# A change to a kernel

A Trainium2 kernel in raw Bass. Each change is traced through the code before it is run; then its result is given, and at the end why.

## The inputs

The reference program's inputs, by name, type and shape:

~~~text
L0_attn_a_x: float32 [8, 256, 256]
L0_attn_a_q_a_w: float32 [192, 256]
L0_attn_a_q_b_w: float32 [2048, 192]
L0_attn_a_kv_a_w: float32 [128, 256]
L0_attn_a_kv_b_w: float32 [3072, 64]
L0_attn_a_o_w: float32 [256, 2048]
L0_attn_b_wq: float32 [256, 16, 128]
L0_attn_b_wk: float32 [256, 16, 128]
L0_attn_b_wv: float32 [256, 16, 128]
L0_attn_b_wo: float32 [16, 128, 256]
L0_ffn_Wg: float32 [8, 256, 256]
L0_ffn_Wu: float32 [8, 256, 256]
L0_ffn_Wd: float32 [8, 256, 256]
L0_ffn_Wr: float32 [256, 8]
L0_ffn_temperature: float32 [1]
~~~

## The kernel

This version passes the check below. Parts that the changes do not touch are left out, as marked.

~~~python
from contextlib import ExitStack
import concourse.bass as bass
from concourse import mybir
import numpy as np
ALU = mybir.AluOpType
ACT = mybir.ActivationFunctionType
AX = mybir.AxisListType.X
F32 = mybir.dt.float32
F32R = mybir.dt.float32r
P = 128
B, T, D = 8, 256, 256
N = B * T
NT = N // P
KD = D // P
G = 512
NG = N // G
TG = G // P
# ... lines 18 to 20 left out
QR, KVR, ROT, NOPE, VD = 192, 64, 64, 64, 128
E, F = 8, 256
# ... lines 23 to 26 left out
A_PASS, A_K, A_ROT, A_V, A_O = 0, 256, 320, 576, 704
A_COLS = 1216
C_COSA, C_SINA, C_COSB, C_SINB, C_IDENT, C_MASK = 0, 256, 512, 768, 1024, 1152
# ... lines 30 to 34 left out
def norm_signals(nc, ctx, c, name):
    sem = lambda n: ctx.enter_context(nc.semaphore(f"{name}_{n}"))
    v = Core()
    v.moments, v.meanvar, v.shifted, v.rstd, v.normed = c.moments, c.meanvar, c.shifted, c.rstd, c.normed
    v.stats_done, v.var_done, v.rstd_done = sem("stats_done"), sem("var_done"), sem("rstd_done")
    v.normed_done, v.turned, v.hi_done, v.lo_done = sem("normed_done"), sem("turned"), sem("hi_done"), sem("lo_done")
    return v
def norm_stats(nc, c, v, dve, s):
    for i in range(TG):
        nc.vector.bn_stats(v.moments[:, i, :], c.x[:, s * TG + i, :]).then_inc(v.stats_done, 1)
    dve.wait_ge(v.stats_done, (2 * s + 1) * TG)
    for i in range(TG):
        nc.vector.bn_aggr(v.meanvar[:, s % 2, i, :], v.moments[:, i, :]).then_inc(v.stats_done, 1)
    dve.wait_ge(v.stats_done, (2 * s + 2) * TG)
    nc.vector.tensor_scalar(v.shifted[:, s % 2], v.meanvar[:, s % 2, :, 1], EPS, None, ALU.add).then_inc(v.var_done, 1)
# ... lines 50 to 56 left out
        ins = nc.vector.tensor_scalar(v.normed[:, i, :], c.x[:, s * TG + i, :], v.meanvar[:, s % 2, i, 0:1], v.rstd[:, s % 2, i:i + 1], ALU.subtract, ALU.mult)
# ... lines 58 to 65 left out
def norm_hi(nc, c, v, act, s, banks):
    for k in range(KD):
        act.wait_ge(v.turned, KD * s + k + 1)
        nc.scalar.copy(c.xh[:, k, s * G:(s + 1) * G], banks[k]).then_inc(v.hi_done, 1)
def norm_lo(nc, c, v, dve, s, banks):
    for k in range(KD):
        dve.wait_ge(v.hi_done, KD * s + k + 1)
        g = slice(s * G, (s + 1) * G)
        nc.vector.tensor_tensor(c.xl[:, k, g], banks[k], c.xh[:, k, g].bitcast(F32), ALU.subtract).then_inc(v.lo_done, 1)
# ... lines 75 to 79 left out
def opening(nc, c, name, a, x, const, small, temperature, order, weights, stage, stage_in):
    with ExitStack() as ctx:
        sem = lambda n: ctx.enter_context(nc.semaphore(f"{name}_{n}"))
        sb = lambda n, s, d=F32: ctx.enter_context(nc.sbuf_tensor(f"{name}_{n}", s, d))
        small_in = sb("small_in", [P, KD, S_COLS])
        swapped = sb("swapped", [P, 2, G])
        x_in = [sem(f"x_in_{s}") for s in range(NG)]
        const_in, small_read, others_in, small_hi, small_lo = sem("const_in"), sem("small_read"), sem("others_in"), sem("small_hi"), sem("small_lo")
        half_set, wr_zero = sem("half_set"), sem("wr_zero")
        q1_ready, q2_ready, keys_ready = sem("q1_ready"), sem("q2_ready"), sem("keys_ready")
# ... lines 90 to 100 stand in the diff
        def _(sp):
            tiles = lambda s: slice(s * TG, (s + 1) * TG)
            rows = x.rearrange("(t p) d -> p t d", p=P)
            sp.dma_start(c.x[:, tiles(0), :], rows[:, tiles(0), :]).then_inc(x_in[0], 16)
            sp.dma_start(c.const[:], const).then_inc(const_in, 16)
            sp.dma_start(c.x[:, tiles(1), :], rows[:, tiles(1), :]).then_inc(x_in[1], 16)
            sp.dma_start(small_in[:], small).then_inc(small_read, 16)
            for s in range(2, NG):
                sp.dma_start(c.x[:, tiles(s), :], rows[:, tiles(s), :]).then_inc(x_in[s], 16)
            sp.dma_start(c.order[:], order.to_broadcast([P, E])).then_inc(others_in, 16)
            sp.dma_start(c.temperature[:], temperature.to_broadcast([P, 1])).then_inc(others_in, 16)
            sp.dma_start(stage[:], weights[0]).then_inc(stage_in, 16)
        @block.tensor
        def _(pe):
# ... lines 115 to 118 left out
            def project(s, parts):
                pe.wait_ge(norm.lo_done, KD * (s + 1))
                if s == 0:
                    pe.wait_ge(small_lo, 1)
                for m, out, read, count, ready in ((0, Q1, q1_lo, s, q1_ready), (1, Q2, q2_lo, s, q2_ready), (2, KEYS(s), swap_done, s - 1, keys_ready))[parts]:
                    after(pe, read, count)
                    col = slice(m * P, (m + 1) * P)
                    for k in range(KD):
                        ins = matmul3(nc, out, (c.sh[:, k, col], c.sl[:, k, col]), (c.xh[:, k, slot(s)], c.xl[:, k, slot(s)]), k == 0, k == KD - 1)
# ... lines 128 to 151 stand in the diff
            def split_small():
                act.wait_ge(small_read, 16)
# ... lines 154 to 164 stand in the diff
            def keys_values(s):
# ... lines 166 to 183 stand in the diff
            def stats(s):
                dve.wait_ge(x_in[s], 16)
                norm_stats(nc, c, norm, dve, s)
            def split_small():
                dve.wait_ge(small_hi, 1)
                nc.vector.tensor_tensor(c.sl[:], small_in[:, :, 0:S_WR], c.sh[:].bitcast(F32), ALU.subtract)
                nc.vector.tensor_tensor(c.wr[:, :, E:2 * E], small_in[:, :, S_WR:S_WR + E], c.wr[:, :, 0:E].bitcast(F32), ALU.subtract).then_inc(small_lo, 1)
            def queries(s):
                dve.wait_ge(q1_hi, s + 1)
                nc.vector.tensor_tensor(a.q1l[:, slot(s)], Q1, a.q1h[:, slot(s)].bitcast(F32), ALU.subtract).then_inc(q1_lo, 1)
                dve.wait_ge(q2_hi, s + 1)
# ... lines 195 to 200 stand in the diff
            norm_rows(nc, c, norm, dve, 0)
            stats(1)
            norm_lo(nc, c, norm, dve, 0, norm_banks)
            split_small()
            norm_rows(nc, c, norm, dve, 1)
# ... lines 206 to 221 stand in the diff
        def _(pool):
            def rotate(s):
                pool.wait_ge(swap_done, s + 1)
                after(pool, keys_lo, s - 1)
                rows = swapped[64:128, s % 2, :]
                times_table(nc.gpsimd, c, rows, rows, ROT_ROWS, C_SINA).then_inc(sin_done, 1)
# ... lines 228 to 233 stand in the diff
            for s in range(NG):
                if s + 2 < NG:
                    norm_rstd(nc, c, norm, pool, s + 2)
# ... lines 237 to 242 stand in the diff
def every_fourth(keys):
    return keys.rearrange("p (t i b) -> p t b i", i=32, b=4)
def in_fours(keys):
    return keys.rearrange("p (t b i) -> p t b i", i=32, b=4)
def keys_lo_parts(engine, c, a, slot):
    return engine.tensor_tensor(in_fours(a.kl[:, slot]), every_fourth(a.keys[:, slot]), in_fours(a.kh[:, slot].bitcast(F32)), ALU.subtract)
def fold_product(nc, bank, stage, h):
    r = slice(64 * h, 64 * h + 64)
    for m in range(2):
        ins = nc.tensor.matmul(bank[:, m * KVR:(m + 1) * KVR], stage[r, A_PASS + m * P:A_PASS + (m + 1) * P], stage[r, A_K:A_K + KVR], start=True, stop=True)
    return ins
# ... lines 254 to 256 left out
def fold_upper(nc, bank, stage, wh, h):
    for upper, source in fold_parts(bank, stage, wh, h):
        ins = nc.scalar.copy(upper, source)
    return ins
def fold_lower(nc, bank, stage, wh, wl, h):
    for (upper, source), (lower, _) in zip(fold_parts(bank, stage, wh, h), fold_parts(bank, stage, wl, h)):
        ins = nc.vector.tensor_tensor(lower, source, upper.bitcast(F32), ALU.subtract)
    return ins
# ... lines 265 to 267 left out
ALL_ROWS, ROT_ROWS = slice(0, P), slice(64, P)
# ... lines 269 to 272 left out
def swap_a(nc, src, swapped):
    nc.scalar.copy(swapped[64:96], src[96:128])
    return nc.scalar.copy(swapped[96:128], src[64:96])
def swap_b(nc, src, swapped):
    nc.scalar.copy(swapped[0:64], src[64:128])
    return nc.scalar.copy(swapped[64:128], src[0:64])
def times_table(engine, c, out, src, rows, col):
    return engine.tensor_tensor(by_batch(out), by_batch(src), table(c, rows, col), ALU.mult)
def after(engine, semaphore, count):
    if not isinstance(count, int) or count > 0:
        engine.wait_ge(semaphore, count)
PAIRS = 4
# ... lines 285 to 290 stand in the diff
    with ExitStack() as ctx:
# ... lines 292 to 301 stand in the diff
        mh, ml = sb("mh", [P, 2, G], F32R), sb("ml", [P, 2, G], F32R)
# ... lines 303 to 311 stand in the diff
        out_ready, out_added = sem("out_ready"), sem("out_added")
        S = lambda j: c.ps[:, j % 2, :]
        INVERSE = c.ps[:, 2, :]
        PROJ = lambda h: c.ps[:, 3 + h, :]
        MIX = c.ps[:, 5, :]
        OUT = lambda i: c.ps[:, 7 - i, :]
        FOLD = lambda it: OUT(1) if it == 1 else INVERSE
        slot_no = lambda it, s: it * NG + s
        pair_no = lambda it, s, j: (it * NG + s) * PAIRS + j
        batch_head = lambda j: (j // 2, j % 2)
        exists = lambda n, j, by: PAIRS * n + j + by < PAIRS * SLOTS
        at = lambda n: (n // NG, n % NG)
        pair_at = lambda n, j, by: moved(*at(n), j, by)
# ... lines 325 to 331 stand in the diff
        block = ctx.enter_context(nc.Block())
        @block.sync
        def _(sp):
            def load(it):
                sp.wait_ge(wo_ready, it)
                after(sp, fold_rest, it - 1)
                sp.dma_start(stage[:], weights[it]).then_inc(stage_in, 16)
# ... lines 339 to 352 left out
        def _(pe):
            def fold_query(it, n):
                pe.wait_ge(stage_in, 16 * (it + 1))
                after(pe, spread_done, n)
                fold_product(nc, FOLD(it)[:, 0:P], stage, 0).then_inc(fold_ready, 1)
# ... lines 358 to 381 stand in the diff
                if b == 0:
                    pe.wait_ge(q_lo, 2 * slot_no(it, s) + h + 1)
                after(pe, exp_done, g - 1)
                keys = slice(s * G + b * T, s * G + (b + 1) * T)
                for q in range(2):
                    rows = slice(b * T + q * P, b * T + (q + 1) * P)
                    ins = matmul3(nc, S(j)[:, q * T:(q + 1) * T], (qh[:, s % 2, h, rows], ql[:, s % 2, h, rows]), (a.kh[:, keys], a.kl[:, keys]), True, True)
                ins.then_inc(scores_ready, 1)
            def turn_inverse(n):
# ... lines 391 to 393 left out
                if fold_after(n):
                    pe.wait_ge(fold_lo, fold_after(n))
                if s == 1 and it + 1 < HP:
                    pe.wait_ge(wo_lo, it + 2)
# ... lines 398 to 411 left out
            def output(n, i, bank=None):
                (it, s), half = at(n), n // NG % 2
                if i == 0:
                    pe.wait_ge(mix_lo, n + 1)
                    if s == 0:
                        pe.wait_ge(wo_lo, it + 1)
                if bank is None:
                    bank = OUT(i)
# ... lines 420 to 426 left out
            def step(n, j):
# ... lines 428 to 438 left out
                if j == 0 and s == 1 and it + 1 < HP:
                    pe.wait_ge(spread_done, n)
                    fold_output(it + 1, INVERSE)
                if j == 2:
                    mix(n, 0)
                    mix(n, 1)
                    turn_inverse(n)
                if n == SLOTS - 1 and j == 0:
# ... lines 447 to 457 stand in the diff
                project(2, h)
            for j in range(2, PAIRS):
                scores(0, 0, j)
            fold_query(1, 0)
# ... lines 462 to 472 left out
        def _(act):
            def fold_query(it):
                act.wait_ge(fold_ready, 2 * it)
                for h in range(2):
                    ins = fold_upper(nc, FOLD(it)[:, h * P:(h + 1) * P], stage, wh[:, it % 2], h)
                ins.then_inc(fold_hi, 1)
            def fold_output(it, bank):
                act.wait_ge(wo_ready, it + 1)
                nc.scalar.copy(woh[:, it % 2, :], bank[:, 0:D]).then_inc(wo_hi, 1)
            def swap(n, h):
                act.wait_ge(rope_read, 2 * n + h + 1)
                after(act, rotated, 0 if n == 1 else 2 * n + h - 1)
                swap_a(nc, first_bank(n, h), swapped_of(n, h)).then_inc(swap_done, 1)
            def queries_hi(n, h):
                act.wait_ge(rotated, 2 * n + h + 1)
                after(act, scores_ready, PAIRS * (n - 2) + h + 3)
                nc.scalar.copy(qh[:, n % 2, h, :], raw_of(n, h)).then_inc(q_hi, 1)
            def exps(it, s, j):
                n, (b, h) = slot_no(it, s), batch_head(j)
                act.wait_ge(maxed, pair_no(it, s, j) + 1)
                after(act, squares_done, pair_no(it, s, j) - PAIRS + 1)
                after(act, inv_done, n - 1)
                for q in range(2):
                    ins = nc.scalar.activation(probs[:, j, q, :], S(j)[:, q * T:(q + 1) * T], ACT.Exp, bias=negmax[:, j, q:q + 1], accum_out=total[:, s % 2, 2 * b + q, h:h + 1])
                ins.then_inc(exp_done, 1)
            def take_inverse(n):
                act.wait_ge(inverse_ready, n + 1)
                after(act, mixed_done, n)
                nc.scalar.copy(spread[:], INVERSE).then_inc(spread_done, 1)
            def mixed_hi(n):
                act.wait_ge(mixed_done, n + 1)
                after(act, out_ready, 2 * (n - 1))
                nc.scalar.copy(mh[:, n % 2, :], mixed[:]).then_inc(mix_hi, 1)
            def step(n, j):
# ... lines 507 to 509 left out
                if exists(n, j, LEAD):
                    exps(*pair_at(n, j, LEAD))
                if j == 0 and n >= 1:
                    mixed_hi(n - 1)
                if j < 2 and n + 3 < SLOTS:
                    swap(n + 3, j)
                if j == 1 and fold_after(n):
                    fold_query(fold_after(n))
                if j == 1 and s == 1 and it + 1 < HP:
                    fold_output(it + 1, INVERSE)
                if j >= 2 and n + 3 < SLOTS:
# ... lines 521 to 542 stand in the diff
            exps(0, 1, 1)
            for n in range(SLOTS):
                for j in range(PAIRS):
                    step(n, j)
            mixed_hi(SLOTS - 1)
# ... lines 548 to 550 left out
        def _(dve):
            def fold_query(it):
                dve.wait_ge(fold_hi, it)
                for h in range(2):
                    (upper, source), _ = fold_parts(FOLD(it)[:, h * P:(h + 1) * P], stage, wh[:, it % 2], h)
                    ins = nc.vector.tensor_tensor(wl[:, it % 2, :, h, 0:KVR], source, upper.bitcast(F32), ALU.subtract)
                ins.then_inc(fold_lo, 1)
            def fold_output(it, bank):
                dve.wait_ge(wo_hi, it + 1)
                nc.vector.tensor_tensor(wol[:, it % 2, :], bank[:, 0:D], woh[:, it % 2, :].bitcast(F32), ALU.subtract).then_inc(wo_lo, 1)
            def rope(n, h):
                m = 2 * n + h
                dve.wait_ge(proj_ready, m + 1)
                after(dve, q_lo, 0 if n < 2 else h + 1 if n == 2 else m - 1)
                times_table(nc.vector, c, raw_of(n, h), first_bank(n, h), ALL_ROWS, C_COSA).then_inc(rope_read, 1)
            def sines(n, h):
# ... lines 567 to 575 stand in the diff
            def turn_squares(it, s, j):
                n = slot_no(it, s)
                dve.wait_ge(exp_done, pair_no(it, s, j) + 1)
                after(dve, landed[n % 2], LANDED * (n // 2))
                nc.vector.transpose(out=squares[n % 2][:, :, :, j, :], in_=probs[:, j].rearrange("p q (k b i) -> p b (q k) i", k=2, b=4)).then_inc(squares_done, 1)
# ... lines 581 to 589 left out
            def add_out(n, i, bank=None):
                dve.wait_ge(out_ready, 2 * n + i + 1)
                t = n % NG * TG + 2 * i
                nc.vector.tensor_tensor(c.x[:, t:t + 2, :], (OUT(i) if bank is None else bank).rearrange("p (t d) -> p t d", d=D), c.x[:, t:t + 2, :], ALU.add).then_inc(out_added, 1)
# ... lines 594 to 596 left out
            def step(n, j):
# ... lines 598 to 609 left out
                if j < 2 and n + 3 < SLOTS:
                    rope(n + 3, j)
                if j == 2 and n + 3 < SLOTS:
                    sines(n + 3, 1)
# ... lines 614 to 616 left out
                    invert(n + 1)
                if last and s >= 2 and j == 2:
                    normalise_stats(s - 2)
                if last and s >= 2 and j == 3:
# ... lines 621 to 646 stand in the diff
            turn_squares(0, 0, 2)
            turn_squares(0, 0, 3)
            invert(0)
            row_max(0, 1, 1)
            dve.wait_ge(q_lo, 4)
            turn_squares(0, 1, 0)
# ... lines 653 to 666 left out
        def _(pool):
            def rotate(n, h):
                rows, other = raw_of(n, h)[64:128], swapped_of(n, h)[64:128]
                if n < 3:
                    pool.wait_ge(sin_done, 2 * n + h + 1)
                elif h == 1:
                    pool.wait_ge(sin_done, n + 4)
                else:
                    pool.wait_ge(swap_done, 2 * n + h + 1)
                    times_table(nc.gpsimd, c, other, other, ROT_ROWS, C_SINA).then_inc(side_done, 1)
                    pool.wait_ge(side_done, n - 2)
                pool.wait_ge(rope_read, 2 * n + h + 1)
                nc.gpsimd.tensor_tensor(rows, rows, other, ALU.add).then_inc(rotated, 1)
                pool.wait_ge(rotated, 2 * n + h + 1)
            def queries_lo(n, h):
                pool.wait_ge(q_hi, 2 * n + h + 1)
                if n == 1 and h == 0:
                    pool.wait_ge(q_lo, 2)
                nc.gpsimd.tensor_tensor(ql[:, n % 2, h, :], raw_of(n, h), qh[:, n % 2, h, :].bitcast(F32), ALU.subtract).then_inc(q_lo, 1)
                pool.wait_ge(q_lo, 2 * n + h + 1)
            def widen(n):
                pool.wait_ge(inv_done, n + 1)
                after(pool, inverse_ready, n)
                nc.gpsimd.tensor_copy(wide[:], inv[:].unsqueeze(3).to_broadcast([P, TG, 2, KVR])).then_inc(wide_done, 1)
                pool.wait_ge(wide_done, n + 1)
            def mixed_lo(n):
                pool.wait_ge(mix_hi, n + 1)
                nc.gpsimd.tensor_tensor(ml[:, n % 2, :], mixed[:], mh[:, n % 2, :].bitcast(F32), ALU.subtract).then_inc(mix_lo, 1)
                pool.wait_ge(mix_lo, n + 1)
            def fold_rest_parts(it):
                pool.wait_ge(fold_hi, it)
# ... lines 698 to 706 stand in the diff
                rotate(2, h)
            for h in range(2):
                queries_lo(2, h)
            fold_rest_parts(1)
# ... lines 711 to 732 left out
def first_weights_b(nc, b):
    def upper(act):
        act.wait_ge(b.stage_in, 16)
        for part in PARTS_B:
            nc.scalar.copy(flat_b(b.wh[:, 0, part]), flat_b(b.stage[:, part])).then_inc(b.w_hi, 1)
        act.wait_ge(b.wo_in, 16)
        nc.scalar.copy(b.woh[:, 0], b.wo_stage[:]).then_inc(b.wo_hi, 1)
    def lower(dve):
        for i, part in enumerate(PARTS_B):
            dve.wait_ge(b.w_hi, i + 1)
            nc.vector.tensor_tensor(flat_b(b.wl[:, 0, part]), flat_b(b.stage[:, part]), flat_b(b.wh[:, 0, part]).bitcast(F32), ALU.subtract).then_inc(b.w_lo, 1)
        dve.wait_ge(b.wo_hi, 1)
        nc.vector.tensor_tensor(b.wol[:, 0], b.wo_stage[:], b.woh[:, 0].bitcast(F32), ALU.subtract).then_inc(b.wo_lo, 1)
    return upper, lower
def first_projections_b(nc, c, b, pe, norm):
    pe.wait_ge(b.w_lo, 1)
    pe.wait_ge(norm.lo_done, KD)
    for i, bank in enumerate(first_banks_b(c)):
# ... lines 751 to 753 left out
        ins.then_inc(b.proj_ready, 1)
def attention_b(nc, c, name, b, w_qkv, w_out, stage, wo_stage, stage_in, wo_in, own_norm, norm, ahead):
    W, SQ, LEAD = T + P, 32, 7
    LANDED = 4 * 16
    with ExitStack() as ctx:
        sem = lambda n: ctx.enter_context(nc.semaphore(f"{name}_{n}"))
        sb = lambda n, s, d=F32: ctx.enter_context(nc.sbuf_tensor(f"{name}_{n}", s, d))
        wh, wl, woh, wol = b.wh, b.wl, b.woh, b.wol
        qk = sb("qk", [P, 2, 4, G])
        swapped = sb("swapped", [P, 2, G])
        values = sb("values", [P, 2, TG, 2 * P])
# ... lines 765 to 769 left out
        w_hi, w_lo, wo_hi, wo_lo, proj_ready = b.w_hi, b.w_lo, b.wo_hi, b.wo_lo, b.proj_ready
        rope_read, rotated, values_done = sem("rope_read"), sem("rotated"), sem("values_done")
        scores_ready, maxed, exp_done, inv_done = sem("scores_ready"), sem("maxed"), sem("exp_done"), sem("inv_done")
        squares_done, landed = sem("squares_done"), [sem("landed_even"), sem("landed_odd")]
        pv_done, mix_hi, mix_lo = sem("pv_done"), sem("mix_hi"), sem("mix_lo")
        vproj_ready, out_ready, half_added, out_added = sem("vproj_ready"), sem("out_ready"), sem("half_added"), sem("out_added")
        swap_done, sin_done = sem("swap_done"), sem("sin_done")
        S = lambda j: c.ps[:, j % 2, :]
        PROJ = lambda i: c.ps[:, 3 + i % 2, :]
        VALUES = c.ps[:, 2, :]
        FIRST = first_banks_b(c)
        MIX = lambda h: c.ps[:, 5 + h, :]
        OUT = c.ps[:, 7, :]
# ... lines 783 to 813 left out
        def _(pe):
            def project(it, half, s, i):
                n = slot_no(it, s)
                if i == 0 and s == 0:
                    pe.wait_ge(w_lo, 2 * it + 1)
                pe.wait_ge(rope_read, 4 * n + i - 1)
                pe.wait_ge(swap_done, 4 * n + i - 1)
                col = slice((i // 2) * P, (i // 2) * P + P)
                g = slice(s * G, (s + 1) * G)
                for k in range(KD):
                    ins = matmul3(nc, PROJ(i), (wh[:, half, i % 2, k, col], wl[:, half, i % 2, k, col]), (c.xh[:, k, g], c.xl[:, k, g]), k == 0, k == KD - 1)
                ins.then_inc(proj_ready, 1)
# ... lines 826 to 930 left out
        def _(act):
# ... lines 932 to 942 left out
            def swap(it, s, i):
                m = 4 * slot_no(it, s) + i
                act.wait_ge(rope_read, m + 1)
                after(act, rotated, m - 1)
                swap_b(nc, PROJ(i), swapped[:, i % 2, :]).then_inc(swap_done, 1)
            def exps(it, s, j):
                g = pair_no(it, s, j)
                act.wait_ge(maxed, g + 1)
                for q in range(2):
                    ins = nc.scalar.activation(probs[:, j, span[q]], probs[:, j, span[q]], ACT.Exp, scale=-1.0, bias=negmax[:, j, q:q + 1], accum_out=total[:, j, q:q + 1])
                ins.then_inc(exp_done, 1)
# ... lines 954 to 1017 left out
        def _(dve):
# ... lines 1019 to 1024 left out
            def rope(it, s, i):
                m = 4 * slot_no(it, s) + i
                dve.wait_ge(proj_ready, m + 1)
                times_table(nc.vector, c, qk[:, s % 2, i, :], PROJ(i), ALL_ROWS, C_COSB).then_inc(rope_read, 1)
            def first_rope(i):
                dve.wait_ge(proj_ready, i + 1)
                times_table(nc.vector, c, qk[:, 0, i, :], FIRST[i], ALL_ROWS, C_COSB).then_inc(rope_read, 1)
                after(dve, rotated, i - 1)
                times_table(nc.vector, c, swapped[0:64, i % 2, :], FIRST[i][64:128], slice(64, 128), C_SINB)
                times_table(nc.vector, c, swapped[64:128, i % 2, :], FIRST[i][0:64], slice(0, 64), C_SINB).then_inc(swap_done, 1)
            def row_max(it, s, j):
                dve.wait_ge(scores_ready, pair_no(it, s, j) + 1)
                for q in range(2):
                    mask = c.const[:, C_MASK + (1 - q) * P:C_MASK + 2 * P]
                    ins = nc.vector.tensor_tensor_reduce(out=probs[:, j, span[q]], in0=S(j)[:, span[q]], in1=mask, scale=-1.0, scalar=3e38, op0=ALU.add, op1=ALU.min, accum_out=negmax[:, j, q:q + 1])
                ins.then_inc(maxed, 1)
# ... lines 1041 to 1043 left out
            def turn_squares(it, s, j):
                after(dve, landed[s % 2], LANDED * (2 * it + s // 2))
                nc.vector.transpose(out=squares[:, s % 2, :, :, j, :], in_=probs[:, j].rearrange("p (k i b) -> p b k i", k=3, b=4)).then_inc(squares_done, 1)
# ... lines 1047 to 1145 left out
        def _(pool):
# ... lines 1147 to 1152 left out
            def rotate(n):
                for i in range(4):
                    m = 4 * n + i
                    pool.wait_ge(swap_done, m + 1)
                    rows, other = qk[:, n % 2, i, :], swapped[:, i % 2, :]
                    times_table(nc.gpsimd, c, other, other, ALL_ROWS, C_SINB).then_inc(sin_done, 1)
                    pool.wait_ge(sin_done, m - 3)
                    pool.wait_ge(rope_read, m + 1)
                    nc.gpsimd.tensor_tensor(rows, rows, other, ALU.add).then_inc(rotated, 1)
# ... lines 1162 to 1165 left out
def experts(nc, c, name, weights, stage, stage_in, own_norm, ahead=(), norm=None, result=None, b=None):
    with ExitStack() as ctx:
        sem = lambda n: ctx.enter_context(nc.semaphore(f"{name}_{n}"))
        sb = lambda n, s, d=F32: ctx.enter_context(nc.sbuf_tensor(f"{name}_{n}", s, d))
# ... lines 1170 to 1177 left out
        wh, wl = sb("wh", [P, 2, 3, KD, F], F32R), sb("wl", [P, 2, 3, KD, F], F32R)
# ... lines 1179 to 1186 left out
        OUT = lambda i: c.ps[:, 4 + i, :].rearrange("p (t d) -> p t d", d=D)
# ... lines 1188 to 1454 left out
def hybrid_kernel(nc, x, const, order, small, temperature, wa, wb_qkv, wb_out, wf, out):
    with ExitStack() as ctx:
        sb = lambda n, s, d=F32: ctx.enter_context(nc.sbuf_tensor(n, s, d))
# ... lines 1458 to 1461 left out
        c.ident = c.const[:, C_IDENT:C_IDENT + P]
# ... lines 1463 to 1473 left out
        a_in, b_in, bo_in = (ctx.enter_context(nc.semaphore(n)) for n in ("a_weights_in", "b_weights_in", "b_output_weights_in"))
        f1_in, f2_in = ([ctx.enter_context(nc.semaphore(f"{f}_weights_in_{e}")) for e in ("even", "odd")] for f in ("f1", "f2"))
        stored = [ctx.enter_context(nc.semaphore(f"stored_{s}")) for s in range(NG)]
        c.moments, c.meanvar = sb("moments", [P, TG, 6]), sb("meanvar", [P, 2, TG, 2])
        c.shifted, c.rstd = sb("shifted", [P, 2, TG]), sb("rstd", [P, 2, TG])
        c.normed = sb("normed", [P, TG, D])
        norm2, norm3, norm4 = (norm_signals(nc, ctx, c, n) for n in ("norm2", "norm3", "norm4"))
        c.ps = ctx.enter_context(nc.psum_tensor("ps", [P, 8, 512], F32))
        with ExitStack() as inner:
            sa = lambda n, s, d=F32: inner.enter_context(nc.sbuf_tensor(n, s, d))
            a = Core()
            a.q1h, a.q1l, a.q2 = sa("q1h", [P, N], F32R), sa("q1l", [P, N], F32R), sa("q2", [P, N], F32R)
# ... lines 1486 to 1491 stand in the diff
        with ExitStack() as inner:
            sb, sem = lambda n, s, d=F32: inner.enter_context(nc.sbuf_tensor(n, s, d)), lambda n: inner.enter_context(nc.semaphore(f"ab_{n}"))
            b = Core()
            b.wh, b.wl = sb("b_wh", [P, 2, 3, KD, 2 * P], F32R), sb("b_wl", [P, 2, 3, KD, 2 * P], F32R)
            b.woh, b.wol = sb("b_woh", [P, 2, 2, D], F32R), sb("b_wol", [P, 2, 2, D], F32R)
            b.w_hi, b.w_lo, b.wo_hi, b.wo_lo, b.proj_ready = sem("w_hi"), sem("w_lo"), sem("wo_hi"), sem("wo_lo"), sem("proj_ready")
            b.stage, b.wo_stage, b.stage_in, b.wo_in = b_stage, bo_stage, b_in, bo_in
# ... lines 1499 to 1511 left out
    half = 64
# ... lines 1513 to 1563 left out
~~~

## The check

Each version is built for the chip and then run in the instruction-level simulator with its race detector on. The run must end, and the outputs must be finite and agree with the reference within bounds. A version can fail by a data race, a semaphore race, a deadlock, NaN or inf, wrong values, a read of memory that it has not written, or a refusal by the build. The simulator fills memory that was never written with NaN and refuses most reads of bytes that still belong to an earlier tile.

## Change 1, to the kernel above

~~~diff
--- before.py
+++ after.py
@@ -90,11 +90,13 @@
         q1_hi, q1_lo, q2_hi, q2_lo = sem("q1_hi"), sem("q1_lo"), sem("q2_hi"), sem("q2_lo")
         rope_read, swap_done, sin_done, rotated = sem("rope_read"), sem("swap_done"), sem("sin_done"), sem("rotated")
         keys_hi, keys_lo, turned, values_done = sem("keys_hi"), sem("keys_lo"), sem("turned"), sem("values_done")
-        fold_ready, fold_hi = sem("fold_ready"), sem("fold_hi")
+        fold_ready, fold_hi, fold_lo = sem("fold_ready"), sem("fold_hi"), sem("fold_lo")
         norm, norm_banks = norm_signals(nc, ctx, c, "norm1"), [c.ps[:, 0, :], c.ps[:, 1, :]]
         Q1, Q2 = c.ps[:, 2, :], c.ps[:, 3, :]
         KEYS = lambda s: c.ps[:, 4 + s % 2, :]
-        TURNED = lambda s: c.ps[:, 6 + s % 2, 0:TG * KVR]
+        TURNED = c.ps[:, 6, 0:TG * KVR]
+        SPARE = c.ps[:, 7, :]
+        FIRST = lambda h: c.ps[:, 3 - h, :]
         slot = lambda s: slice(s * G, (s + 1) * G)
         block = ctx.enter_context(nc.Block())
         @block.sync
@@ -128,24 +130,41 @@
                     ins.then_inc(ready, 1)
             def turn_keys(s):
                 pe.wait_ge(rope_read, s + 1)
-                after(pe, values_done, s - 1)
+                after(pe, values_done, s)
                 for i in range(TG):
                     t = s * TG + i
-                    ins = nc.tensor.transpose(TURNED(s)[:, i * KVR:(i + 1) * KVR], a.keys[0:KVR, t * P:(t + 1) * P], c.ident[0:KVR, 0:KVR])
+                    ins = nc.tensor.transpose(TURNED[:, i * KVR:(i + 1) * KVR], a.keys[0:KVR, t * P:(t + 1) * P], c.ident[0:KVR, 0:KVR])
                 ins.then_inc(turned, 1)
+            def fold():
+                pe.wait_ge(stage_in, 16)
+                fold_product(nc, SPARE[:, 0:P], stage, 0).then_inc(fold_ready, 1)
+                pe.wait_ge(fold_ready, 1)
+                fold_product(nc, SPARE[:, P:2 * P], stage, 1)
+                fold_output_product(nc, SPARE[:, 2 * P:], stage).then_inc(a.wo_ready, 1)
+            def first_queries(h):
+                pe.wait_ge(fold_lo, 1)
+                pe.wait_ge(a.wo_lo, 1)
+                pe.wait_ge(q2_lo, 1)
+                after(pe, a.rope_read, h)
+                after(pe, a.swap_done, h)
+                project_a(nc, a, 0, 0, h, SPARE).then_inc(a.proj_ready, 1)
+            def second_queries(h):
+                pe.wait_ge(q2_lo, NG)
+                project_a(nc, a, 0, 1, h, FIRST(h)).then_inc(a.proj_ready, 1)
             turn_rows(0)
             project(0, slice(0, 2))
             turn_rows(1)
             project(0, slice(2, 3))
+            fold()
             for s in range(1, NG):
                 if s + 1 < NG:
                     turn_rows(s + 1)
                 project(s, slice(0, 3))
                 turn_keys(s - 1)
-            pe.wait_ge(stage_in, 16)
-            pe.wait_ge(q2_lo, NG)
-            for h, bank in ((0, Q1), (1, Q2)):
-                fold_product(nc, bank, stage, h).then_inc(fold_ready, 1)
+                if s < NG - 1:
+                    first_queries(s - 1)
+            for h in range(2):
+                second_queries(h)
             turn_keys(NG - 1)
         @block.scalar
         def _(act):
@@ -154,11 +173,25 @@
                 act.wait_ge(wr_zero, 1)
                 nc.scalar.copy(c.sh[:], small_in[:, :, 0:S_WR])
                 nc.scalar.copy(c.wr[:, :, 0:E], small_in[:, :, S_WR:S_WR + E]).then_inc(small_hi, 1)
+            def fold():
+                act.wait_ge(a.wo_ready, 1)
+                for h in range(2):
+                    ins = fold_upper(nc, SPARE[:, h * P:(h + 1) * P], stage, a.wh[:, 0], h)
+                ins.then_inc(fold_hi, 1)
+                nc.scalar.copy(a.woh[:, 0, :], SPARE[:, 2 * P:]).then_inc(a.wo_hi, 1)
+            def first_swap(h):
+                act.wait_ge(a.rope_read, h + 1)
+                swap_a(nc, SPARE, a.swapped[:, h, :]).then_inc(a.swap_done, 1)
+            def first_hi(h):
+                act.wait_ge(a.rotated, h + 1)
+                nc.scalar.copy(a.qh[:, 0, h, :], a.raw[:, h, :]).then_inc(a.q_hi, 1)
             def queries(s):
                 act.wait_ge(q1_ready, s + 1)
                 nc.scalar.copy(a.q1h[:, slot(s)], Q1).then_inc(q1_hi, 1)
                 act.wait_ge(q2_ready, s + 1)
                 nc.scalar.copy(a.q2[:, slot(s)], Q2).then_inc(q2_hi, 1)
+                if s == 0:
+                    fold()
                 act.wait_ge(rope_read, s + 1)
                 after(act, rotated, s - 1)
                 swap_a(nc, KEYS(s), swapped[:, s % 2, :]).then_inc(swap_done, 1)
@@ -166,18 +199,21 @@
                 act.wait_ge(rotated, s + 1)
                 nc.scalar.copy(in_fours(a.kh[:, slot(s)]), every_fourth(a.keys[:, slot(s)])).then_inc(keys_hi, 1)
                 act.wait_ge(turned, s + 1)
-                nc.scalar.copy(a.values[:, s * TG:(s + 1) * TG, :], TURNED(s).rearrange("p (t d) -> p t d", d=KVR)).then_inc(values_done, 1)
+                nc.scalar.copy(a.values[:, s * TG:(s + 1) * TG, :], TURNED.rearrange("p (t d) -> p t d", d=KVR)).then_inc(values_done, 1)
             norm_hi(nc, c, norm, act, 0, norm_banks)
             split_small()
             for s in range(NG):
+                if s == 2:
+                    first_swap(0)
                 if s + 1 < NG:
                     norm_hi(nc, c, norm, act, s + 1, norm_banks)
                 queries(s)
                 if s >= 1:
                     keys_values(s - 1)
-            for h, bank in ((0, Q1), (1, Q2)):
-                act.wait_ge(fold_ready, h + 1)
-                fold_upper(nc, bank, stage, a.wh[:, 0], h).then_inc(fold_hi, 1)
+                if s == 2:
+                    first_swap(1)
+            first_hi(0)
+            first_hi(1)
             keys_values(NG - 1)
         @block.vector
         def _(dve):
@@ -195,6 +231,23 @@
                 nc.vector.tensor_tensor(a.q2[64:128, slot(s)], Q2[64:128], a.q2[64:128, slot(s)].bitcast(F32), ALU.subtract).then_inc(q2_lo, 1)
                 dve.wait_ge(keys_ready, s + 1)
                 times_table(nc.vector, c, a.keys[:, slot(s)], KEYS(s), ALL_ROWS, C_COSA).then_inc(rope_read, 1)
+            def fold():
+                dve.wait_ge(fold_hi, 1)
+                dve.wait_ge(a.wo_hi, 1)
+                for h in range(2):
+                    ins = fold_lower(nc, SPARE[:, h * P:(h + 1) * P], stage, a.wh[:, 0], a.wl[:, 0], h)
+                ins.then_inc(fold_lo, 1)
+                nc.vector.tensor_tensor(a.wol[:, 0, :], SPARE[:, 2 * P:], a.woh[:, 0, :].bitcast(F32), ALU.subtract).then_inc(a.wo_lo, 1)
+            def first_rope(h):
+                dve.wait_ge(a.proj_ready, h + 1)
+                times_table(nc.vector, c, a.raw[:, h, :], SPARE, ALL_ROWS, C_COSA).then_inc(a.rope_read, 1)
+            def first_sines(h):
+                dve.wait_ge(a.swap_done, h + 1)
+                rows = a.swapped[64:128, h, :]
+                times_table(nc.vector, c, rows, rows, ROT_ROWS, C_SINA).then_inc(a.sin_done, 1)
+            def first_lo(h):
+                dve.wait_ge(a.q_hi, h + 1)
+                nc.vector.tensor_tensor(a.ql[:, 0, h, :], a.raw[:, h, :], a.qh[:, 0, h, :].bitcast(F32), ALU.subtract).then_inc(a.q_lo, 1)
             nc.vector.memset(c.minus_half[:], -0.5).then_inc(half_set, 1)
             nc.vector.memset(c.wr[:].bitcast(F32), 0.0).then_inc(wr_zero, 1)
             stats(0)
@@ -206,16 +259,24 @@
             for s in range(NG):
                 if s + 2 < NG:
                     stats(s + 2)
+                if s == 2:
+                    first_rope(0)
                 if s + 1 < NG:
                     norm_lo(nc, c, norm, dve, s + 1, norm_banks)
                 if s + 2 < NG:
                     norm_rows(nc, c, norm, dve, s + 2)
                 queries(s)
+                if s == 0:
+                    fold()
+                if s == 2:
+                    first_sines(0)
+                    first_rope(1)
+                if s == 3:
+                    first_sines(1)
             dve.wait_ge(others_in, 32)
             nc.vector.reciprocal(c.inv_temperature[:], c.temperature[:])
-            for h, bank in ((0, Q1), (1, Q2)):
-                dve.wait_ge(fold_hi, h + 1)
-                fold_lower(nc, bank, stage, a.wh[:, 0], a.wl[:, 0], h)
+            first_lo(0)
+            first_lo(1)
             dve.wait_ge(keys_hi, NG)
             keys_lo_parts(nc.vector, c, a, slot(NG - 1))
         @block.gpsimd
@@ -228,6 +289,11 @@
                 pool.wait_ge(sin_done, s + 1)
                 pool.wait_ge(rope_read, s + 1)
                 nc.gpsimd.tensor_tensor(a.keys[64:128, slot(s)], a.keys[64:128, slot(s)], swapped[64:128, s % 2, :], ALU.add).then_inc(rotated, 1)
+            def first_rotate(h):
+                pool.wait_ge(a.sin_done, h + 1)
+                pool.wait_ge(a.rope_read, h + 1)
+                nc.gpsimd.tensor_tensor(a.raw[64:128, h, :], a.raw[64:128, h, :], a.swapped[64:128, h, :], ALU.add).then_inc(a.rotated, 1)
+                pool.wait_ge(a.rotated, h + 1)
             pool.wait_ge(half_set, 1)
             norm_rstd(nc, c, norm, pool, 0)
             norm_rstd(nc, c, norm, pool, 1)
@@ -237,6 +303,9 @@
                     pool.wait_ge(norm.rstd_done, s + 3)
                 rotate(s)
                 pool.wait_ge(rotated, s + 1)
+                if s == NG - 1:
+                    for h in range(2):
+                        first_rotate(h)
                 if s >= 1:
                     pool.wait_ge(keys_hi, s)
                     keys_lo_parts(nc.gpsimd, c, a, slot(s - 1)).then_inc(keys_lo, 1)
@@ -285,6 +354,17 @@
 def moved(it, s, j, by):
     at = PAIRS * s + j + by
     return it + at // (PAIRS * NG), at // PAIRS % NG, at % PAIRS
+def project_a(nc, a, half, s, h, out):
+    g = slice(s * G, (s + 1) * G)
+    nc.tensor.matmul(out, a.wl[:, half, 0, h, :], a.q1h[:, g], start=True, stop=False)
+    nc.tensor.matmul(out, a.wh[:, half, 0, h, :], a.q1l[:, g], start=False, stop=False)
+    nc.tensor.matmul(out, a.wl[:, half, 1, h, :], a.q2[:, g], start=False, stop=False)
+    nc.tensor.matmul(out, a.wh[:, half, 1, h, :], a.q2[:, g], start=False, stop=False)
+    return nc.tensor.matmul(out, a.wh[:, half, 0, h, :], a.q1h[:, g], start=False, stop=True)
+def fold_output_product(nc, bank, stage):
+    for h in range(2):
+        ins = nc.tensor.matmul(bank[64 * h:64 * h + 64, 0:D], stage[:, A_V + h * KVR:A_V + (h + 1) * KVR], stage[:, A_O + h * D:A_O + (h + 1) * D], start=True, stop=True)
+    return ins
 def attention_a(nc, c, name, a, weights, stage, stage_in, norm, ahead):
     SQ, LEAD, SLOTS = 32, 6, HP * NG
     LANDED = 4 * 16
@@ -292,10 +372,7 @@
         sem = lambda n: ctx.enter_context(nc.semaphore(f"{name}_{n}"))
         sb = lambda n, s, d=F32: ctx.enter_context(nc.sbuf_tensor(f"{name}_{n}", s, d))
         wh, wl = a.wh, a.wl
-        woh, wol = sb("woh", [P, 2, D], F32R), sb("wol", [P, 2, D], F32R)
-        raw = sb("raw", [P, 2, G])
-        qh, ql = sb("qh", [P, 2, 2, G], F32R), sb("ql", [P, 2, 2, G], F32R)
-        swapped = sb("swapped", [P, 2, G])
+        woh, wol, raw, qh, ql, swapped = a.woh, a.wol, a.raw, a.qh, a.ql, a.swapped
         negmax, total, inv = sb("negmax", [P, PAIRS, 2]), sb("total", [P, 2, TG, 2]), sb("inv", [P, TG, 2])
         probs = sb("probs", [P, PAIRS, 2, T])
         wide, spread, mixed = sb("wide", [P, TG, 2, KVR]), sb("spread", [P, G]), sb("mixed", [P, G])
@@ -303,9 +380,9 @@
         squares = [m.rearrange("p (b g j i) -> p b g j i", b=4, g=4, j=PAIRS) for m in a.squares]
         probsT = [m.rearrange("p (a g j i) -> p a g j i", a=4, g=4, j=PAIRS) for m in (sb("probsT", [P, 2 * PAIRS * T])[:], a.probsT)]
         fold_ready, fold_hi, fold_lo, fold_rest = sem("fold_ready"), sem("fold_hi"), sem("fold_lo"), sem("fold_rest")
-        wo_ready, wo_hi, wo_lo = sem("wo_ready"), sem("wo_hi"), sem("wo_lo")
-        proj_ready, rope_read, swap_done, sin_done, side_done = sem("proj_ready"), sem("rope_read"), sem("swap_done"), sem("sin_done"), sem("side_done")
-        rotated, q_hi, q_lo = sem("rotated"), sem("q_hi"), sem("q_lo")
+        wo_ready, wo_hi, wo_lo = a.wo_ready, a.wo_hi, a.wo_lo
+        proj_ready, rope_read, swap_done, sin_done, side_done = a.proj_ready, a.rope_read, a.swap_done, a.sin_done, sem("side_done")
+        rotated, q_hi, q_lo = a.rotated, a.q_hi, a.q_lo
         scores_ready, maxed, exp_done, inv_done, wide_done, mixed_done = sem("scores_ready"), sem("maxed"), sem("exp_done"), sem("inv_done"), sem("wide_done"), sem("mixed_done")
         squares_done, landed = sem("squares_done"), [sem("landed_even"), sem("landed_odd")]
         inverse_ready, spread_done, pv_done, mix_hi, mix_lo = sem("inverse_ready"), sem("spread_done"), sem("pv_done"), sem("mix_hi"), sem("mix_lo")
@@ -325,7 +402,7 @@
         def fold_after(n):
             it, s = at(n)
             return it + 2 if s == NG - 1 and it + 2 < HP else None
-        first_bank = lambda n, h: c.ps[:, (3 + h, 5 - 3 * h)[n], :] if n < 2 else PROJ(h)
+        first_bank = lambda n, h: c.ps[:, 3 - h, :] if n == 1 else PROJ(h)
         raw_of = lambda n, h: a.keys[:, h * G:(h + 1) * G] if n == 1 else raw[:, h, :]
         swapped_of = lambda n, h: a.keys[:, (2 + h) * G:(3 + h) * G] if n == 1 else swapped[:, h, :]
         norm_banks = [PROJ(0), PROJ(1)]
@@ -358,24 +435,16 @@
                 pe.wait_ge(fold_ready, 2 * it - 1)
                 fold_product(nc, FOLD(it)[:, P:2 * P], stage, 1).then_inc(fold_ready, 1)
             def fold_output(it, bank):
-                for h in range(2):
-                    ins = nc.tensor.matmul(bank[64 * h:64 * h + 64, 0:D], stage[:, A_V + h * KVR:A_V + (h + 1) * KVR], stage[:, A_O + h * D:A_O + (h + 1) * D], start=True, stop=True)
-                ins.then_inc(wo_ready, 1)
+                fold_output_product(nc, bank, stage).then_inc(wo_ready, 1)
             def project(n, h):
                 (it, s), half = at(n), n // NG % 2
                 if s == 0:
                     after(pe, fold_lo, it)
                     after(pe, fold_rest, it)
-                free = 0 if n < 2 else h + 1 if n == 2 else 2 * n + h - 1
+                free = 3 - 3 * h if n == 2 else 2 * n + h - 1
                 after(pe, rope_read, free)
                 after(pe, swap_done, free)
-                g = slice(s * G, (s + 1) * G)
-                out = first_bank(n, h)
-                nc.tensor.matmul(out, wl[:, half, 0, h, :], a.q1h[:, g], start=True, stop=False)
-                nc.tensor.matmul(out, wh[:, half, 0, h, :], a.q1l[:, g], start=False, stop=False)
-                nc.tensor.matmul(out, wl[:, half, 1, h, :], a.q2[:, g], start=False, stop=False)
-                nc.tensor.matmul(out, wh[:, half, 1, h, :], a.q2[:, g], start=False, stop=False)
-                nc.tensor.matmul(out, wh[:, half, 0, h, :], a.q1h[:, g], start=False, stop=True).then_inc(proj_ready, 1)
+                project_a(nc, a, half, s, h, PROJ(h)).then_inc(proj_ready, 1)
             def scores(it, s, j):
                 g = pair_no(it, s, j)
                 b, h = batch_head(j)
@@ -447,11 +516,6 @@
                     pe.wait_ge(rope_read, 2 * SLOTS)
                     pe.wait_ge(swap_done, 2 * SLOTS)
                     norm_turn(nc, c, norm, pe, 0, norm_banks)
-            pe.wait_ge(stage_in, 16)
-            fold_output(0, OUT(0))
-            for n in range(2):
-                for h in range(2):
-                    project(n, h)
             for j in range(2):
                 scores(0, 0, j)
             for h in range(2):
@@ -521,22 +585,17 @@
                     queries_hi(n + 3, j - 2)
                 if n == SLOTS - 1 and j == 0:
                     norm_hi(nc, c, norm, act, 0, norm_banks)
-            fold_output(0, OUT(0))
-            swap(0, 0)
-            swap(0, 1)
             swap(1, 0)
-            queries_hi(0, 0)
+            exps(0, 0, 0)
             swap(1, 1)
-            queries_hi(0, 1)
+            exps(0, 0, 1)
             queries_hi(1, 0)
-            exps(0, 0, 0)
+            swap(2, 0)
+            exps(0, 0, 2)
             queries_hi(1, 1)
-            exps(0, 0, 1)
-            swap(2, 0)
             swap(2, 1)
-            exps(0, 0, 2)
+            exps(0, 0, 3)
             queries_hi(2, 0)
-            exps(0, 0, 3)
             queries_hi(2, 1)
             fold_query(1)
             exps(0, 1, 0)
@@ -567,9 +626,6 @@
                 dve.wait_ge(swap_done, 2 * n + h + 1)
                 rows = swapped_of(n, h)[64:128]
                 times_table(nc.vector, c, rows, rows, ROT_ROWS, C_SINA).then_inc(sin_done, 1)
-            def queries_lo(n, h):
-                dve.wait_ge(q_hi, 2 * n + h + 1)
-                nc.vector.tensor_tensor(ql[:, n % 2, h, :], raw[:, h, :], qh[:, n % 2, h, :].bitcast(F32), ALU.subtract).then_inc(q_lo, 1)
             def row_max(it, s, j):
                 dve.wait_ge(scores_ready, pair_no(it, s, j) + 1)
                 nc.vector.tensor_reduce(negmax[:, j, :], S(j).rearrange("p (q t) -> p q t", q=2), AX, ALU.max, negate=True).then_inc(maxed, 1)
@@ -621,26 +677,19 @@
                     norm_rows(nc, c, norm, dve, s - 2)
                 if last and s == 3 and j == 1:
                     norm_lo(nc, c, norm, dve, 0, norm_banks)
-            fold_output(0, OUT(0))
-            rope(0, 0)
-            rope(0, 1)
             rope(1, 0)
-            sines(0, 0)
+            row_max(0, 0, 0)
             rope(1, 1)
-            sines(0, 1)
+            row_max(0, 0, 1)
             sines(1, 0)
-            queries_lo(0, 0)
+            rope(2, 0)
+            row_max(0, 0, 2)
             sines(1, 1)
-            queries_lo(0, 1)
-            row_max(0, 0, 0)
-            row_max(0, 0, 1)
-            rope(2, 0)
             rope(2, 1)
-            row_max(0, 0, 2)
+            row_max(0, 0, 3)
             sines(2, 0)
-            row_max(0, 0, 3)
+            turn_squares(0, 0, 0)
             sines(2, 1)
-            turn_squares(0, 0, 0)
             turn_squares(0, 0, 1)
             fold_query(1)
             row_max(0, 1, 0)
@@ -698,9 +747,8 @@
                 rot = stage[:, A_ROT:A_ROT + 4 * ROT].rearrange("p (m h d) -> p m h d", m=2, h=2)
                 nc.gpsimd.tensor_tensor(wl[:, it % 2, :, :, KVR:P], rot, wh[:, it % 2, :, :, KVR:P].bitcast(F32), ALU.subtract).then_inc(fold_rest, 1)
                 pool.wait_ge(fold_rest, it)
-            for n in range(2):
-                for h in range(2):
-                    rotate(n, h)
+            for h in range(2):
+                rotate(1, h)
             for h in range(2):
                 queries_lo(1, h)
             for h in range(2):
@@ -1486,6 +1534,12 @@
             a.keys, a.kh, a.kl = sa("keys", [P, N]), sa("kh", [P, N], F32R), sa("kl", [P, N], F32R)
             a.wh, a.wl = sa("a_wh", [P, 2, 2, 2, P], F32R), sa("a_wl", [P, 2, 2, 2, P], F32R)
             a.values = sa("values", [P, NT, KVR])
+            a.woh, a.wol = sa("a_woh", [P, 2, D], F32R), sa("a_wol", [P, 2, D], F32R)
+            a.raw, a.swapped = sa("a_raw", [P, 2, G]), sa("a_swapped", [P, 2, G])
+            a.qh, a.ql = sa("a_qh", [P, 2, 2, G], F32R), sa("a_ql", [P, 2, 2, G], F32R)
+            sem = lambda n: inner.enter_context(nc.semaphore(f"aa_{n}"))
+            a.wo_ready, a.wo_hi, a.wo_lo, a.proj_ready, a.rope_read = sem("wo_ready"), sem("wo_hi"), sem("wo_lo"), sem("proj_ready"), sem("rope_read")
+            a.swap_done, a.sin_done, a.rotated, a.q_hi, a.q_lo = sem("swap_done"), sem("sin_done"), sem("rotated"), sem("q_hi"), sem("q_lo")
             a.squares, a.probsT = [f_stages[:, 0:2 * PAIRS * T], a.keys[:]], b_stages[:]
             opening(nc, c, "open", a, x, const, small, temperature, order, wa, a_stage, a_in)
             attention_a(nc, c, "aa", a, wa, a_stage, a_in, norm2, [(f_stage[:, e], wf[e], f1_in[e]) for e in range(2)])
~~~

### Trace

1. Hunks in order.
- Opening names: `fold_lo` added; `TURNED` is bank 6 only, `SPARE` bank 7, `FIRST(h)` bank 3-h.
- Opening PE: `turn_keys` waits `values_done` s; `fold`, `first_queries`, `second_queries` added.
- Opening ACT: `fold`, `first_swap`, `first_hi`.
- Opening DVE: `fold`, `first_rope`, `first_sines`, `first_lo`.
- Opening Pool: `first_rotate` at s=3.
- Helpers: `project_a` and `fold_output_product` at module level.
- Attention: buffers and ten semaphores come from `a`; `first_bank` is 3-h for n=1; `free` changes; slot 0 work and slot 1 projections leave; the ACT and DVE prologues are reordered; Pool drops `rotate(0,h)`.
- `hybrid_kernel`: allocates those buffers and semaphores.

2. Space and names. Moved bytes per partition: woh/wol 4 KiB, raw 4, swapped 4, qh/ql 16, so 28 KiB. During attention they were already live. During the opening they join `small_in` and a 4 KiB `swapped`, while attention's own locals (probs 8 KiB, mh/ml 8, probsT 8, wide/spread/mixed 6) are absent. The opening therefore stays below attention's peak. `aa_` semaphore names are disjoint from the ones attention still creates, such as `side_done`.

3. Bank 6. Can `turn_keys(s)` overwrite unread values? It waits `values_done` >= s, and that count rises after ACT's copy for s-1. For s=0 nothing is needed; s=1 needs 1; s=3 needs 3, given by `keys_values(2)` inside ACT's s=3 trip, which depends on `turn_keys(2)` from PE's s=3 trip. No cycle there.

4. Fold in bank 7. PE waits `stage_in` 16 and writes columns 0:128 from row tile 0. `pe.wait_ge(fold_ready, 1)` separates it from row tile 64, which writes 128:256. The output product fills 256:512, exactly D=256. The Trainium skill's PSUM page says different row tiles of one tiling mode collide in one bank × quadrant. Does the h=1 fold collide with the output product? The latter contracts all 128 rows, so its array rows include 64:128; it is not a disjoint row tile beside the first. Its two matmuls go to column tiles 0 and 64, in different quadrants. Every matmul is `start=True, stop=True`, so a cleared written-bit loses no partial sum.

5. Readers of the fold. ACT waits `a.wo_ready` 1, attached to the last matmul; matmuls complete in program order. ACT copies wh, then woh. DVE waits both `fold_hi` 1 and `a.wo_hi` 1 before reading bank 7, so ACT and DVE do not overlap in the bank. `first_queries(0)` waits `fold_lo` and `a.wo_lo` before overwriting. `fold_lower` covers both parts, the rotary part included, so `wl` is complete.

6. `first_queries`. Trips s=1,2 give h=0,1. q1h, q1l and q2 of slot 0 are complete: `q2_lo` 1 is waited, and `project(1)` already waited `q1_lo` 1. h=1 overwrites bank 7 after `a.rope_read` 1 and `a.swap_done` 1, both readers of h=0. ACT reads the bank only after `a.rope_read` h+1, so DVE has left it.

7. Does the opening deadlock? DVE at s=2 blocks in `first_rope(0)` on PE's s=1 trip. That trip needs `turn_rows(2)` (DVE's s=0 `norm_rows`), `project(1)` (`norm_lo(1)` at s=0), `turn_keys(0)` (`rope_read` 1) and the fold results from s=0. All lie earlier. ACT's `first_swap(0)` follows its s=1 trip. PE's s=2 trip needs `values_done` 1 from ACT's s=1 trip, then finishes `first_queries(1)` after DVE's `first_rope(0)` and ACT's `first_swap(0)`. DVE reaches `first_rope(1)` after `queries(2)` and `first_sines(0)`; ACT's `first_swap(1)` is last in s=2. Next, Pool at s=3 waits `a.sin_done` 2 from DVE's end of s=3, which needs `a.swap_done` 2. ACT's `keys_values(2)` needs `rotated` 3 only, so Pool's later block cannot hold it.

8. The tail of slot 0. `first_rotate` waits sines and rope; `first_hi` waits `a.rotated`; `first_lo` waits `a.q_hi`. DVE's raw read is thus ordered after DVE's rope, Pool's add and ACT's copy. Partitions start at 64 for both SBUF inputs of the rotary operations. No GpSimd operand is in PSUM.

9. `second_queries` writes bank 3, then 2, after `q2_lo` 4. DVE's subtractions follow `q1_hi`/`q2_hi`, and q1's subtraction precedes q2's in the queue, so both banks are read out. Nothing else in the opening uses them afterwards.

10. Counts entering attention: `proj_ready` 4, `rope_read`, `swap_done`, `sin_done`, `rotated`, `q_hi`, `q_lo` all 2, `wo_*` 1. `rope(1,0)` waits 3, `swap(1,0)` waits `rope_read` 3, `rotate(1,0)` waits `sin_done` 3, `queries_lo(1,0)` waits `q_hi` 3 and `q_lo` 2. These match. `q_lo` changes owner from DVE to Pool at 2, and Pool waits 2 first. `load(1)` waits `wo_ready` 1, already reached, and every reader of stage 0 finished in the opening.

11. Banks in attention. `project(2,0)` takes bank 3 with `free`=3, the readers of slot 1 h=0. `project(2,1)` takes bank 4 with 0; bank 4 held only opening keys. Is bank 2 safe for `turn_inverse(0)`? The inverse follows `invert(0)`, placed after DVE's `rope(1,1)` and after `turn_squares(0,0,3)`, which waits `exp_done` 4; ACT issued `exps(0,0,3)` after `swap(1,1)`. `widen(0)` waits `inv_done` 1. The first lines of `turn_inverse` are left out; slot 1 h=1 stood in bank 2 before as well (5-3=2).

12. Prologue cycle. PE runs scores 0,1, project(2,h), scores 2,3. Score 2 needs `exp_done` 1, given by ACT's second instruction group. DVE's `rope(2,0)` needs `proj_ready` 5, preceding score 2. ACT's `swap(2,0)` needs `rope_read` 5 and `rotated` 3; `sines(1,0)` precedes `rope(2,0)`. `queries_hi(1,1)` needs `sines(1,1)`, which follows `row_max(0,0,2)`, needing only exp 1. `exps(0,0,3)` needs maxed 4, hence score 3 after `exp_done` 2. Pool reaches `rotate(2,0)` after `q_hi` 4. `queries_hi(2,h)` waits `scores_ready` 3 and 4, so qh slot 0 is free. All advance.

13. Aliases. a.keys serves slot 1's raw and swapped, then `squares[1]`; `dve.wait_ge(q_lo, 4)` remains ahead of `turn_squares(0, 1, 0)`. raw[:, h] is rewritten by `rope(2,h)` after `q_lo` h+1.

14. Weighing. No step leaves an open fault. The riskiest new access is the repeated use of bank 7 by fold and two projections, closed by the `fold_lo`, `a.wo_lo`, `a.rope_read` and `a.swap_done` waits in `first_queries`. A residual doubt is the unseparated tiling change after the second fold product. The forecast is a pass.

Verdict before the run: it passes the check (chance of passing: 85 in 100).

### Result

The version passed the check. It also gave the right result on a Trainium2 chip.

## Why change 1 passed

A near version failed with a data race:

~~~text
PsumBankConflict: PSUM bank conflict (core 0): DVE READ(ps) and the earlier Activation READ(ps) both use PSUM bank 7, partitions 0-31, and nothing orders them: the earlier instruction is Activation instruction #13 and engine DVE is only synchronized with Activation instructions through #12.
Prior Instruction I-274 : ACT TensorCopy out=[dt.float32r@a_woh_set:[[512, 128], [1, 256]]] in=[dt.float32@ps_set+3840:[[4096, 128], [1, 256]]]  update:S[aa_wo_hi]++1
[cut]
~~~

From that version to this one:

~~~diff
--- before.py
+++ after.py
@@ -234,8 +234,8 @@
             def fold():
                 dve.wait_ge(fold_hi, 1)
+                dve.wait_ge(a.wo_hi, 1)
                 for h in range(2):
                     ins = fold_lower(nc, SPARE[:, h * P:(h + 1) * P], stage, a.wh[:, 0], a.wl[:, 0], h)
                 ins.then_inc(fold_lo, 1)
-                dve.wait_ge(a.wo_hi, 1)
                 nc.vector.tensor_tensor(a.wol[:, 0, :], SPARE[:, 2 * P:], a.woh[:, 0, :].bitcast(F32), ALU.subtract).then_inc(a.wo_lo, 1)
             def first_rope(h):
@@ -294,4 +294,5 @@
                 pool.wait_ge(a.rope_read, h + 1)
                 nc.gpsimd.tensor_tensor(a.raw[64:128, h, :], a.raw[64:128, h, :], a.swapped[64:128, h, :], ALU.add).then_inc(a.rotated, 1)
+                pool.wait_ge(a.rotated, h + 1)
             pool.wait_ge(half_set, 1)
             norm_rstd(nc, c, norm, pool, 0)
~~~

The tight place is bank 7, `SPARE`. ACT's `fold` copies columns 0:256 into `a.wh`, raises `fold_hi`, then copies columns 256:512 into `a.woh` and raises `a.wo_hi`. DVE's `fold_lower` reads columns 0:256 of the same bank. In the passing version `dve.wait_ge(a.wo_hi, 1)` stands before `fold_lower`, so all of ACT's reads in `fold` are finished when DVE's first read starts.

In the near version that wait stood after `fold_lower`; only `fold_hi` 1 came before it. The message's earlier instruction is I-274, with input `ps_set+3840`, which is 7 × 512 + 256, and update `S[aa_wo_hi]++1`: ACT's `woh` copy, Activation #13. DVE was synchronized only through #12. The message does not print the DVE instruction; it is likely the first one of `fold_lower`. The other line that differs, `pool.wait_ge(a.rotated, h + 1)`, is a wait on Pool and orders neither of these two engines' reads of bank 7.

The deciding rule is in the message and in the Trainium skill's PSUM page: two engines may not use one bank and 32-partition quadrant at once, even for two reads of different columns. The page reports ScalarE and VectorE reads colliding on chips with error 1004. The near version was not run on a chip.

The next reuse is closed as well: `first_queries` waits `fold_lo`, `a.wo_lo`, and for h=1 `a.rope_read` 1 and `a.swap_done` 1.

The trace in hindsight. Step 5 decided it: both waits precede DVE's first read of bank 7, which is what the near version lacked.

Step 7 is false in "needs `rotated` 3 only": `keys_values(2)` also waits `turned` 3, which PE gives by `turn_keys(2)` without Pool's later block. Step 12 is false in "needing only exp 1": score 2 also follows `project(2,0)`, which waits `rope_read` 3 and `swap_done` 3, both reachable. Neither changes the outcome.

Step 5's "covers both parts" rested on the left-out `fold_parts`, and step 11 on left-out lines of `turn_inverse`. The right result on the chip and the simulator pass support both, and leave the row-tile doubt of steps 4 and 14 without a failure in these runs.

To carry over. When several products are packed into one PSUM bank and two engines evacuate it, check that the second engine waits for the first engine's last access to the whole bank, not just for the columns it needs; two reads of disjoint columns still conflict.
